# A change to a kernel

A Trainium2 kernel in Tile. Each change is traced through the code before it is run; then its result is given, and at the end why.

## The inputs

From the reference program:

~~~python
kernel_name = 'mk_adj_resnorm_d2_adj_512_871908'
def setup_inputs(seed: int = 0):
    np.random.seed(seed)
    _w = jnp.asarray
    def _rec_inputs():
        import jax
        import jax.numpy as jnp
        _gk = jax.random.key(seed)
        x = -0.001547 + 1.001 * jax.random.normal(jax.random.fold_in(_gk, 1), (128, 128, 512), jnp.float32)
        _a = jax.random.bernoulli(jax.random.fold_in(_gk, 2), 0.0625, (128, 128))
        _a = jnp.logical_or(_a, jnp.swapaxes(_a, -1, -2))
        _a = jnp.logical_or(_a, jnp.eye(128, dtype=bool))
        _af = _a.astype(jnp.float32)
        _af = _af * jax.random.uniform(jax.random.fold_in(_gk, 3), (128, 128), jnp.float32, 0.05, 0.237401)
        adj = _af
        return x, adj
    x, adj = _rec_inputs()
    def _L0_gnn_setup():
        import jax, jax.numpy as jnp
        import numpy as np
        key = jax.random.key(seed)
        k1, k2, k3, k4 = jax.random.split(key, 4)
        B, D, N = (4, 128, 512)
        scale = 1.0 / np.sqrt(2 * D)
        x = jax.random.normal(k1, (B, D, N), dtype=jnp.float32)
        W1 = jax.random.normal(k2, (D, D), dtype=jnp.float32) * scale
        W2 = jax.random.normal(k3, (D, D), dtype=jnp.float32) * scale
        b = jax.random.normal(k4, (D,), dtype=jnp.float32) * scale
        return {'x': x, 'W1': W1, 'W2': W2, 'b': b}
    _L0_gnn_all = _L0_gnn_setup()
    _L0_gnn_in = {k: v for k, v in _L0_gnn_all.items() if k in ('b', )}
    del _L0_gnn_all
    def _L1_gnn_setup():
        import jax, jax.numpy as jnp
        import numpy as np
        B, N, D, H = (16, 1025, 512, 8)
        LN_EPS = 1e-05
        def _make_mask(key, n):
            n_proto = n - 1
            adj = jax.random.bernoulli(key, 0.03, (n_proto, n_proto)).astype(jnp.float32)
            adj = jnp.clip(adj + adj.T + jnp.eye(n_proto, dtype=jnp.float32), 0.0, 1.0)
            mask = jnp.zeros((n, n), dtype=jnp.float32)
            mask = mask.at[0, :].set(1.0).at[:, 0].set(1.0)
            mask = mask.at[1:, 1:].set(adj)
            return mask
        key = jax.random.key(seed)
        ks = jax.random.split(key, 7)
        s = 1.0 / np.sqrt(D)
        return {'x': jax.random.normal(ks[0], (B, N, D), dtype=jnp.float32), 'w_qkv': jax.random.uniform(ks[1], (D, 3 * D), dtype=jnp.float32, minval=-s, maxval=s), 'w_proj': jax.random.uniform(ks[2], (D, D), dtype=jnp.float32, minval=-s, maxval=s), 'b_proj': jnp.zeros((D,), dtype=jnp.float32), 'ln_gamma': jnp.ones((D,), dtype=jnp.float32), 'ln_beta': jnp.zeros((D,), dtype=jnp.float32), 'attn_mask': _make_mask(ks[3], N)}
    _L1_gnn_all = _L1_gnn_setup()
    _L1_gnn_in = {k: v for k, v in _L1_gnn_all.items() if k in ('w_qkv', 'w_proj', 'b_proj', 'ln_gamma', 'ln_beta', )}
    del _L1_gnn_all
    return {
        "x": x,
        "adj": adj,
        "L0_gnn_b": _L0_gnn_in["b"],
        "L1_gnn_w_qkv": _L1_gnn_in["w_qkv"],
        "L1_gnn_w_proj": _L1_gnn_in["w_proj"],
        "L1_gnn_b_proj": _L1_gnn_in["b_proj"],
        "L1_gnn_ln_gamma": _L1_gnn_in["ln_gamma"],
        "L1_gnn_ln_beta": _L1_gnn_in["ln_beta"],
    }
~~~

## The kernel

This version passes the check below.

~~~python
from contextlib import ExitStack
import concourse.bass as bass
import concourse.tile as tile
from concourse import mybir
from concourse.masks import make_identity
from concourse._compat import with_exitstack
FP = mybir.dt.float32
FR = mybir.dt.float32r
I32 = mybir.dt.int32
AF = mybir.ActivationFunctionType
ALU = mybir.AluOpType
AX = mybir.AxisListType
H = 8
EPS = 1e-5
MASKED = -1e30
HIGH = -4096
HALF = 4096.0
@with_exitstack
def tile_adj_resnorm_d2(
    ctx: ExitStack,
    tc: tile.TileContext,
    x: bass.AP,
    adj: bass.AP,
    b0: bass.AP,
    w_qkv: bass.AP,
    w_proj: bass.AP,
    b_proj: bass.AP,
    ln_gamma: bass.AP,
    ln_beta: bass.AP,
    out: bass.AP,
):
    nc = tc.nc
    B, T, D = x.shape
    P = 128
    assert T == P and D == 512 and B % 4 == 0
    G = 4
    NG = B // G
    KC = D // P
    HD = D // H
    HP = H // 2
    scale = HD ** -0.5
    const = ctx.enter_context(tc.tile_pool(name="const", bufs=1))
    xpool = ctx.enter_context(tc.tile_pool(name="xpool", bufs=4))
    group = ctx.enter_context(tc.tile_pool(name="group", bufs=1))
    work = ctx.enter_context(tc.tile_pool(name="work", bufs=2))
    small = ctx.enter_context(tc.tile_pool(name="small", bufs=4))
    dram = ctx.enter_context(tc.tile_pool(name="dram", bufs=16, space=bass.MemoryType.DRAM))
    ps_1 = ctx.enter_context(tc.tile_pool(name="ps_1", bufs=4, space=bass.MemoryType.PSUM))
    ps_2 = ctx.enter_context(tc.tile_pool(name="ps_2", bufs=2, space=bass.MemoryType.PSUM))
    xs, x1s, rms, pa, mv0s, pts, hs = {}, {}, {}, {}, {}, {}, {}
    pps, qkTs, vs, pscs, es, ppts, eTs = {}, {}, {}, {}, {}, {}, {}
    pavs, oTs, xbs, os, sums_of, norms = {}, {}, {}, {}, {}, {}
    def load_x(b):
        xt = xpool.tile([P, D], FP, tag="xt", name=f"xt_{b}")
        nc.sync.dma_start(xt, x[b])
        xs[b] = xt
    adj_sb = work.tile([P, D], FP, tag="xh", name="adj_sb")[:, :P]
    nc.scalar.dma_start(adj_sb, adj)
    b0_sb = const.tile([P, 1], FP, name="b0_sb")
    nc.scalar.dma_start(b0_sb, b0.rearrange("(p o) -> p o", o=1))
    ident = const.tile([P, P], FP, name="ident")
    make_identity(nc, ident)
    adjT_ps = ps_1.tile([P, P], FP, tag="ps1", name="adjT_ps")
    nc.tensor.transpose(adjT_ps, adj_sb, ident)
    adjT = const.tile([P, P], FP, name="adjT")
    nc.vector.tensor_copy(adjT, adjT_ps)
    mask = const.tile([P, P], FP, name="mask")
    nc.vector.tensor_scalar(mask, adj_sb, 0.0, MASKED, op0=ALU.is_equal, op1=ALU.mult)
    mask_b = mask[:, None, :].to_broadcast([P, H, P])
    w_h = const.tile([P, KC, 3 * D], FR, name="w_h")
    w_l = const.tile([P, KC, 3 * D], FR, name="w_l")
    w_d = const.tile([P, KC, 3 * D], FR, name="w_d")
    p_h = const.tile([P, KC, D], FR, name="p_h")
    p_l = const.tile([P, KC, D], FR, name="p_l")
    p_d = const.tile([P, KC, D], FR, name="p_d")
    qkv_forms, proj_forms = (w_h, w_l, w_d), (p_h, p_l, p_d)
    raws = {}
    def part(c):
        if c < KC:
            return w_qkv[c * P : (c + 1) * P, 2 * D :], [w[:, c, 2 * D :] for w in qkv_forms]
        if c >= 3 * KC:
            c -= 3 * KC
            return w_proj[c * P : (c + 1) * P, :], [w[:, c, :] for w in proj_forms]
        n, k = divmod(c - KC, 2)
        cs = slice(k * D + n * P, k * D + (n + 1) * P)
        return w_qkv[:, cs].rearrange("(c p) f -> p c f", p=P), [w[:, :, cs] for w in qkv_forms]
    def shaped(c, t):
        return t.rearrange("p (c f) -> p c f", c=KC) if KC <= c < 3 * KC else t
    def load_w(c):
        if c < 3 * KC:
            raws[c] = work.tile([P, H * P], FP, tag="e", bufs=4, name=f"wraw_{c}")[:, :D]
        else:
            raws[c] = work.tile([P, D], FP, tag="o", bufs=4, name=f"wraw_{c}")
        nc.sync.dma_start(shaped(c, raws[c]), part(c)[0])
    def split_w(c):
        _, (dst_h, dst_l, dst_d) = part(c)
        raw = raws.pop(c)
        wh = work.tile([P, D], FP, tag="xh", name=f"wh_{c}")
        nc.vector.tensor_scalar(wh.bitcast(I32), raw.bitcast(I32), HIGH, None, op0=ALU.bitwise_and)
        nc.scalar.copy(dst_h, shaped(c, wh))
        nc.vector.tensor_tensor(raw, raw, wh, op=ALU.subtract)
        nc.scalar.activation(dst_l, shaped(c, raw), AF.Copy, scale=HALF)
        nc.vector.scalar_tensor_tensor(
            dst_d, shaped(c, wh), -1.0 / HALF, shaped(c, raw), op0=ALU.mult, op1=ALU.add,
        )
    def row(vec):
        return bass.AP(tensor=vec.tensor, offset=vec.offset, ap=[[0, P], [1, D]])
    gamma_sb = const.tile([P, D], FP, name="gamma_sb")
    mhalf = const.tile([P, G], FP, name="mhalf")
    nc.vector.memset(mhalf, -0.5)
    square = const.tile([P, D], mybir.dt.bfloat16, name="square")
    nc.scalar.activation(mhalf, mhalf, AF.Copy)
    def load_gamma():
        nc.sync.dma_start(gamma_sb, row(ln_gamma))
    def conv(b):
        g, i = divmod(b, G)
        if i == 0:
            rms[g] = small.tile([P, G], FP, tag="rm", bufs=2, name=f"rm_{g}")
        pa[b] = ps_1.tile([P, D], FP, tag="ps1", name=f"pa_{b}")
        nc.tensor.matmul(pa[b], adjT, xs[b], start=True, stop=True)
    def conv_max(b):
        g, i = divmod(b, G)
        nc.vector.tensor_reduce(rms[g][:, i : i + 1], pa.pop(b), AX.X, ALU.max)
    def relu_0(b, n):
        g, i = divmod(b, G)
        r = rms[g][:, i : i + n]
        nc.gpsimd.tensor_scalar(r, r, b0_sb, 0.0, op0=ALU.add, op1=ALU.max)
    def add_0(b):
        g, i = divmod(b, G)
        if i == 0:
            mv0s[g] = small.tile([P, G, 3], FP, tag="sum0", bufs=2, name=f"sum0_{g}")
        nc.scalar.activation(
            xs[b], xs[b], AF.Identity, bias=rms[g][:, i : i + 1], accum_out=mv0s[g][:, i, 0:1],
        )
    def stats_0(b):
        g, i = divmod(b, G)
        squares(xs[b], mv0s[g][:, i, :])
    def rstd_0(b, n):
        g, i = divmod(b, G)
        total, ssq, nmean = (mv0s[g][:, i : i + n, k] for k in range(3))
        nc.gpsimd.tensor_scalar(nmean, total, -1.0 / D, None, op0=ALU.mult)
        deviation(ssq, n)
        nc.gpsimd.tensor_tensor(nmean, nmean, ssq, op=ALU.mult)
        for k in range(n):
            norms[b + k, 0] = ssq[:, k : k + 1], nmean[:, k : k + 1]
    def norm_0(b):
        rstd, nm = norms.pop((b, 0))
        nc.scalar.activation(xs[b], xs[b], AF.Identity, bias=nm, scale=rstd)
    def keep_0(b):
        x1s[b] = dram.tile([P, D], FP, tag="x1", name=f"x1_{b}")
        nc.sync.dma_start(x1s[b], xs[b])
    def beta_0(b):
        nc.gpsimd.dma_start(x1s[b], row(ln_beta), accum_op=ALU.add)
    def transpose_x(b):
        g, i = divmod(b, G)
        pts[b] = ps_1.tile([P, KC, P], FP, tag="ps1", name=f"ptx_{b}")
        xt = xs[b]
        for c in range(KC):
            nc.tensor.transpose(pts[b][:, c, :], xt[:, c * P : (c + 1) * P], ident)
    x_forms = [group.tile([P, KC, G, P], FR, name=f"x_{n}") for n in "hld"]
    def split(key, src, dsts):
        fh, fl, fd = dsts
        xh = work.tile([P, KC, P], FP, tag="xh", name=f"xh_{key}")
        nc.vector.tensor_scalar(xh.bitcast(I32), src.bitcast(I32), HIGH, None, op0=ALU.bitwise_and)
        hs[key] = fh, xh
        nc.vector.tensor_tensor(fl, src, xh, op=ALU.subtract)
        nc.vector.scalar_tensor_tensor(
            fd, fl.bitcast(FP), -HALF, xh, op0=ALU.mult, op1=ALU.add,
        )
    def split_x(b):
        split(b, pts.pop(b), [f[:, :, b % G, :] for f in x_forms])
    def split_high(key):
        nc.scalar.copy(*hs.pop(key))
    def product(key, two, terms):
        if two:
            pp = ps_2.tile([P, 2, D], FP, tag="ps2", name=f"pp_{key}")
            pm, pd = pp[:, 0, :], pp[:, 1, :]
        else:
            pm = ps_1.tile([P, D], FP, tag="ps1", name=f"pm_{key}")
            pd = ps_1.tile([P, D], FP, tag="ps1", name=f"pd_{key}")
        for kc in range(KC):
            h, l, _ = terms(kc)
            nc.tensor.matmul(pm, *h, start=(kc == 0), stop=False)
            nc.tensor.matmul(pm, *l, start=False, stop=(kc == KC - 1))
        for kc in range(KC):
            nc.tensor.matmul(pd, *terms(kc)[2], start=(kc == 0), stop=(kc == KC - 1))
        pps[key] = pm, pd
    def dense(g, j, two):
        parts = [*zip(x_forms, qkv_forms)]
        if j < G:
            product((g, j), two, lambda kc: [(f[:, kc, j, :], w[:, kc, 2 * D :]) for f, w in parts])
            return
        c, k = divmod(j - G, 2)
        cs = slice(k * D + c * P, k * D + (c + 1) * P)
        product(
            (g, j), two,
            lambda kc: [(w[:, kc, cs], f[:, kc].rearrange("p g t -> p (g t)")) for f, w in parts],
        )
    def dense_to(g, j):
        if j < G:
            if (g, j) not in vs:
                vs[g, j] = group.tile([P, D], FP, tag="v", bufs=6, name=f"v_{g}_{j}")
            return vs[g, j]
        if g not in qkTs:
            qkTs[g] = group.tile([P, 2 * KC, G, P], FP, tag="qkT", name=f"qkT_{g}")
        c, k = divmod(j - G, 2)
        return qkTs[g][:, k * KC + c].rearrange("p g t -> p (g t)")
    def dense_main(g, j):
        nc.scalar.activation(dense_to(g, j), pps[g, j][0], AF.Copy, scale=1.0 + 1.0 / HALF)
    def dense_rest(g, j):
        dst = dense_to(g, j)
        nc.vector.tensor_tensor(dst, dst, pps.pop((g, j))[1], op=ALU.add)
    def scores(b):
        g, i = divmod(b, G)
        qkT = qkTs[g]
        pscs[b] = psc = ps_2.tile([P, 2, HP, P], FP, tag="ps2", name=f"psc_{b}")
        for hp in range(HP):
            for s in range(2):
                hs = slice(s * HD, (s + 1) * HD)
                nc.tensor.matmul(
                    psc[:, s, hp, :], qkT[hs, hp, i, :], qkT[hs, KC + hp, i, :],
                    start=True, stop=True,
                )
    def masked(b):
        e = work.tile([P, H, P], FP, tag="e", bufs=4, name=f"e_{b}")
        nc.vector.scalar_tensor_tensor(
            e, pscs.pop(b).rearrange("p s a m -> p (s a) m"), scale, mask_b,
            op0=ALU.mult, op1=ALU.add,
        )
        es[b] = e
    def row_max(b):
        nmax = small.tile([P, H], FP, tag="nmax", name=f"nmax_{b}")
        nc.vector.tensor_reduce(nmax, es[b], AX.X, ALU.max, negate=True)
        es[b] = es[b], nmax
    def exps(b):
        e, nmax = es[b]
        sums = small.tile([P, H], FP, tag="sums", name=f"sums_{b}")
        for j in range(H):
            nc.scalar.activation(
                e[:, j, :], e[:, j, :], AF.Exp, bias=nmax[:, j : j + 1],
                accum_out=sums[:, j : j + 1],
            )
        es[b] = e, sums
    def weights(b):
        e, sums = es[b]
        nc.vector.reciprocal(sums, sums)
        nc.vector.tensor_tensor(e, e, sums[:, :, None].to_broadcast([P, H, P]), op=ALU.mult)
    def transpose_e(b):
        e, _ = es.pop(b)
        ppts[b] = ps_2.tile([P, H, P], FP, tag="ps2", name=f"ppt_{b}")
        for j in range(H):
            nc.tensor.transpose(ppts[b][:, j, :], e[:, j, :], ident)
    def weights_T(b):
        eTs[b] = work.tile([P, H, P], FP, tag="eT", bufs=2, name=f"eT_{b}")
        nc.scalar.copy(eTs[b], ppts.pop(b))
    def attend(b):
        g, i = divmod(b, G)
        eT, v = eTs.pop(b), vs.pop((g, i))
        pavs[b] = ps_1.tile([P, HP, P], FP, tag="ps1", name=f"pav_{b}")
        for hp in range(HP):
            for s in range(2):
                h = 2 * hp + s
                nc.tensor.matmul(
                    pavs[b][s * HD : (s + 1) * HD, hp, :], v[:, h * HD : (h + 1) * HD],
                    eT[:, s * HP + hp, :], start=True, stop=True,
                )
    def heads(b):
        n = b - (B - 2 * G)
        if n < 0:
            oTs[b] = [work.tile([P, HP, P], FR, tag=f"o{n}", bufs=1, name=f"o{n}_{b}") for n in "hld"]
        else:
            oTs[b] = [w[:, :, n * P : (n + 1) * P] for w in qkv_forms]
        split(("o", b), pavs.pop(b), oTs[b])
    def residual(b):
        if b < B - 2 * G:
            xbs[b] = work.tile([P, D], FP, tag="xb", bufs=2, name=f"xb_{b}")
        else:
            xbs[b] = xpool.tile([P, D], FP, tag="xt", name=f"xb_{b}")
        nc.sync.dma_start(xbs[b], x1s.pop(b))
    def project(b):
        parts = [*zip(oTs.pop(b), proj_forms)]
        product(("o", b), b % 2 == 0, lambda kc: [(f[:, kc, :], w[:, kc, :]) for f, w in parts])
    def bias(b):
        os[b] = work.tile([P, D], FP, tag="o", bufs=4, name=f"o_{b}")
        nc.sync.dma_start(os[b], row(b_proj))
    def projected_main(b):
        nc.vector.scalar_tensor_tensor(
            os[b], pps["o", b][0], 1.0 + 1.0 / HALF, os[b], op0=ALU.mult, op1=ALU.add,
        )
    def projected_rest(b):
        add_sum(b, 1, pps.pop(("o", b))[1], 1.0, os[b])
    def residual_o(b):
        if b < B - G:
            nc.gpsimd.dma_start(xbs[b], os[b], accum_op=ALU.add)
    def add_sum(b, n, in0, scalar, in1):
        s = sums_of[b, n] = small.tile([P, 3], FP, tag=f"sum{n}", name=f"sum{n}_{b}")
        nc.vector.scalar_tensor_tensor(
            os[b], in0, scalar, in1, op0=ALU.mult, op1=ALU.add, accum_out=s[:, 0:1],
        )
    def squares(x, s):
        nc.scalar.activation(
            square, x, AF.Square, bias=s[:, 0:1], scale=-float(D), accum_out=s[:, 1:2],
        )
    def deviation(s, n):
        nc.gpsimd.tensor_scalar(s, s, float(D) ** -3, EPS, op0=ALU.mult, op1=ALU.add)
        nc.gpsimd.tensor_tensor(s, s, mhalf[:, :n], op=ALU.pow)
    def stats(b, n):
        s = sums_of[b, n]
        squares(os[b], s)
        nc.gpsimd.tensor_scalar(s[:, 2:3], s[:, 0:1], -1.0 / D, None, op0=ALU.mult)
        deviation(s[:, 1:2], 1)
        if n == 2:
            nc.gpsimd.tensor_tensor(s[:, 2:3], s[:, 2:3], s[:, 1:2], op=ALU.mult)
    def norm_1(b):
        o, s, xb = os[b], sums_of.pop((b, 1)), xbs.pop(b)
        if b >= B - G:
            nc.vector.tensor_tensor(xb, xb, o, op=ALU.add)
        nc.vector.scalar_tensor_tensor(
            o, o, s[:, 2:3], gamma_sb, op0=ALU.add, op1=ALU.mult,
        )
        add_sum(b, 2, o, s[:, 1:2], xb)
    def norm_2(b):
        o = os.pop(b)
        s = sums_of.pop((b, 2))
        nc.scalar.activation(o, o, AF.Identity, bias=s[:, 2:3], scale=s[:, 1:2])
        nc.sync.dma_start(out[b], o)
    plan = []
    def at(place, f, *a):
        plan.append((place, len(plan), f, a))
    def weights_step(b, u):
        at(u, transpose_e, b)
        at(u + 1.0, weights_T, b)
        return u + 0.9
    def x_step(b, u):
        at(u, transpose_x, b)
        at(u + 0.5, split_x, b)
        at(u + 3.0, split_high, b)
        return u + 0.45
    def scores_step(b, u):
        at(u, scores, b)
        at(u + 1.0, masked, b)
        return u + 1.0
    def attend_step(b, u, ready):
        at(u, attend, b)
        at(max(u + 1.0, ready), heads, b)
        at(max(u + 1.0, ready) + 0.8, split_high, ("o", b))
        return u + 1.0
    def conv_step(b, u):
        at(u, conv, b)
        at(u + 1.0, conv_max, b)
        return u + 0.9
    def dense_step(g, j, u, two):
        at(u, dense, g, j, two)
        at(u + 1.9, dense_main, g, j)
        at(u + 2.8, dense_rest, g, j)
        return u + 2.8
    def project_step(b, u):
        at(u - 5.0, bias, b)
        at(u, project, b)
        at(u + 1.9, projected_main, b)
        at(u + 2.8, projected_rest, b)
        return u + 2.8
    def normed(b, u, v, w, z):
        at(u - 9.0, residual, b)
        at(u - 3.0, residual_o, b)
        at(u, stats, b, 1)
        at(v, norm_1, b)
        at(w, stats, b, 2)
        at(z, norm_2, b)
    def layer_0(b, u, adds, norms):
        at(u, relu_0, b, 2)
        for i in range(2):
            at(adds + 0.9 * i, add_0, b + i)
            at(adds + 1.8 + 0.9 * i, stats_0, b + i)
        at(adds + 3.7, rstd_0, b, 2)
        for i in range(2):
            at(norms + 1.5 * i, norm_0, b + i)
            at(norms + 1.0 + 1.5 * i, keep_0, b + i)
            at(norms + 25.0 + 1.5 * i, beta_0, b + i)
    def first_pair(g, t):
        last, now, nxt = (g - 1) * G, g * G, (g + 1) * G
        u = t
        if g:
            for i in range(2):
                u = weights_step(last + i, u)
        for i in range(2):
            u = x_step(nxt + i, u)
        for i in range(2):
            at(u + 0.5, load_x, nxt + G + i) if g + 2 < NG else None
        for i in range(2):
            u = scores_step(now + i, u)
        if g:
            for i in range(2):
                u = attend_step(last + i, u, u + 1.0 + 5.3 * i)
        for i in range(2):
            u = dense_step(g, 2 + i, u, i == 1)
            if g:
                u = project_step(last + i, u)
        return u
    def second_pair(g, t):
        last, now, nxt = (g - 1) * G, g * G, (g + 1) * G
        u = t
        if g:
            for i in range(2, 4):
                u = weights_step(last + i, u)
        for i in range(2, 4):
            u = x_step(nxt + i, u)
        for i in range(2, 4):
            at(u + 0.5, load_x, nxt + G + i) if g + 2 < NG else None
        for i in range(2, 4):
            u = scores_step(now + i, u)
        if g:
            for i in range(2, 4):
                u = attend_step(last + i, u, u + 1.0 + (0.0, 7.1 if g + 2 < NG else 5.3)[i - 2])
        return u
    def dense_phase(g, t):
        last, far = (g - 2) * G, (g + 1) * G
        u = t
        def convs(i, u):
            if far < B:
                for k in range(i, i + 2):
                    u = conv_step(far + k, u)
            return u
        if g:
            u = convs(0, u)
        for n in range(2 * KC):
            if g == 0 and n in (2, 4):
                u = convs(n - 2, u)
            u = dense_step(g, G + n, u, n % 2 == 0 or n == 1 and g > 1)
            if n < 2 and g > 1:
                u = project_step(last + 2 + n, u)
            if n == 1 and g:
                u = convs(2, u)
        if g < NG - 1:
            for i in range(2):
                u = dense_step(g, i, u, i == 0)
        return u
    for b in range(G):
        at(-20, load_x, b)
        u = -15 + 1.75 * b
        at(u, conv, b)
        at(u + 1.8, conv_max, b)
        at(u + 2.5, relu_0, b, 1)
        at(u + 2.9, add_0, b)
        at(u + 3.6, stats_0, b)
        at(u + 4.5, rstd_0, b, 1)
        at(u + 6.0, norm_0, b)
        at(u + 7.0, keep_0, b)
        at(30.0 + b, beta_0, b)
        at(u + 7.0, transpose_x, b)
        at(u + 8.2 + 0.2 * b, split_x, b)
        at(u + 8.5 + 0.2 * b, split_high, b)
        at(u + 9.0, load_x, G + b)
    order = [*range(KC, 3 * KC), *range(KC), *range(3 * KC, 4 * KC)]
    places = [-7.5, -6.9, -4.5, 2.0, 5.0, 8.0, 11.0, 14.0, 17.0, 19.0, 21.0, 23.0, 56.0, 62.0, 68.0, 74.0]
    for n, (c, place) in enumerate(zip(order, places)):
        at(places[n - 4] + 0.1 if n >= 4 else -19, load_w, c)
        at(place, split_w, c)
    at(25.0, load_gamma)
    layer_0(G, 12.0, 13.0, 19.0)
    layer_0(G + 2, 19.0, 20.0, 34.0)
    t = dense_phase(0, 0.0)
    for g in range(NG - 1):
        last, far = (g - 1) * G, (g + 2) * G
        u = first_pair(g, t)
        u = second_pair(g, u)
        for i in range(G):
            at(t + (8.7, 13.5, 29.5, 34.0)[i], row_max, g * G + i)
            at(t + (10.3, 15.5, 30.5, 36.0)[i], exps, g * G + i)
            at(t + (24.0, 30.0, 42.0, 46.0)[i], weights, g * G + i)
        if g:
            normed(last, t + 22.0, t + 31.5, t + 35.5, t + 39.5)
            normed(last + 1, t + 31.0, t + 39.5, t + 43.0, t + 47.0)
            normed(last + 2, t + 45.0, t + 48.5, t + 52.0, t + 56.0)
            normed(last + 3, t + 52.0, t + 56.0, t + 60.0, t + 66.0)
        if far < B:
            for i, places in enumerate(((30.5, 39.5, 53.0), (43.0, 46.0, 66.5)) if g else ((16.0, 17.0, 24.0), (23.0, 24.0, 34.0))):
                layer_0(far + 2 * i, *(t + p for p in places))
        t = dense_phase(g + 1, u)
    g = NG - 1
    last, now = (g - 1) * G, g * G
    u = t
    def finish_step(b, u):
        at(u - 12.0, residual, b)
        at(u + 4.0, residual_o, b)
        at(u + 5.6, stats, b, 1)
        at(u + 8.5, norm_1, b)
        at(u + 12.0, stats, b, 2)
        at(u + 16.5, norm_2, b)
        return project_step(b, u)
    def finish_step(b, u):
        at(u - 12.0, residual, b)
        at(u + 4.0, residual_o, b)
        at(u + 5.6, stats, b, 1)
        at(u + 8.5, norm_1, b)
        at(u + 12.0, stats, b, 2)
        at(u + 16.5, norm_2, b)
        return project_step(b, u)
    for p in (0, 2):
        for i in (p, p + 1):
            u = weights_step(last + i, u)
        for i in (p, p + 1):
            u = scores_step(now + i, u)
        for i in (p, p + 1):
            u = attend_step(last + i, u, 0.0)
        for i in (p, p + 1):
            u = dense_step(g, i, u, i % 2 == 0)
            u = finish_step(last + i, u)
    for i in range(4):
        v = t + (6.0, 9.0, 22.0, 25.0)[i]
        at(v, row_max, now + i)
        at(v + 1.0, exps, now + i)
        at(v + 5.0, weights, now + i)
    for p in (0, 2):
        for i in (p, p + 1):
            u = weights_step(now + i, u)
        for i in (p, p + 1):
            u = attend_step(now + i, u, 0.0)
        if p == 0:
            u = finish_step(now, u)
            u = finish_step(now + 1, u)
    u = finish_step(now + 2, u)
    u = finish_step(now + 3, u)
    def run(steps, engines):
        with tc.manual_schedule(engines=engines):
            for _, _, f, a in steps:
                f(*a)
    plan.sort(key=lambda p: p[:2])
    run([p for p in plan if p[0] < 0], None)
    run([p for p in plan if p[0] >= 0], {mybir.EngineType.PE, mybir.EngineType.Activation})
_INS = [
    "x", "adj", "L0_gnn_b", "L1_gnn_w_qkv", "L1_gnn_w_proj", "L1_gnn_b_proj",
    "L1_gnn_ln_gamma", "L1_gnn_ln_beta",
]
def kernel(**inputs):
    import numpy as _np
    import concourse.bacc as _bacc
    import concourse.tile as _tile
    from concourse.bass_utils import run_bass_kernel_spmd as _run
    nc = _bacc.Bacc("TRN2", target_bir_lowering=False, num_devices=1)
    arrays, args = {}, []
    for name in _INS:
        a = _np.ascontiguousarray(inputs[name])
        arrays[f"in_{name}_dram"] = a
        args.append(nc.dram_tensor(f"in_{name}_dram", a.shape, mybir.dt.from_np(a.dtype), kind="ExternalInput").ap())
    args.append(nc.dram_tensor("out_dram", inputs["x"].shape, FP, kind="ExternalOutput").ap())
    with _tile.TileContext(nc) as tc:
        tile_adj_resnorm_d2(tc, *args)
    r = _run(nc, [arrays], core_ids=[0])
    return r.results[0]["out_dram"]
~~~

## The check

Each version is built for the chip and then run in the instruction-level simulator with its race detector on. The run must end, and the outputs must be finite and agree with the reference within bounds. A version can fail by a data race, a semaphore race, a deadlock, NaN or inf, wrong values, a read of memory that it has not written, or a refusal by the build. The simulator fills memory that was never written with NaN and refuses most reads of bytes that still belong to an earlier tile. Tile gives a tile its slot at its first write; tiles of one tag take their slots in the order in which the code first writes them, while other ready work may be reordered; a deadlock over slots is found when the kernel is built.

## Change 1, to the kernel above

~~~diff
--- before.py
+++ after.py
@@ -7,6 +7,7 @@
 FP = mybir.dt.float32
 FR = mybir.dt.float32r
 I32 = mybir.dt.int32
+U16 = mybir.dt.uint16
 AF = mybir.ActivationFunctionType
 ALU = mybir.AluOpType
 AX = mybir.AxisListType
@@ -48,7 +49,7 @@
     ps_1 = ctx.enter_context(tc.tile_pool(name="ps_1", bufs=4, space=bass.MemoryType.PSUM))
     ps_2 = ctx.enter_context(tc.tile_pool(name="ps_2", bufs=2, space=bass.MemoryType.PSUM))
     xs, x1s, rms, pa, mv0s, pts, hs = {}, {}, {}, {}, {}, {}, {}
-    pps, qkTs, vs, pscs, es, ppts, eTs = {}, {}, {}, {}, {}, {}, {}
+    pps, qkTs, vs, pscs, es, rows, eTs = {}, {}, {}, {}, {}, {}, {}
     pavs, oTs, xbs, os, sums_of, norms = {}, {}, {}, {}, {}, {}
     def load_x(b):
         xt = xpool.tile([P, D], FP, tag="xt", name=f"xt_{b}")
@@ -199,7 +200,7 @@
     def dense_to(g, j):
         if j < G:
             if (g, j) not in vs:
-                vs[g, j] = group.tile([P, D], FP, tag="v", bufs=6, name=f"v_{g}_{j}")
+                vs[g, j] = group.tile([P, D], FP, tag="v", bufs=4, name=f"v_{g}_{j}")
             return vs[g, j]
         if g not in qkTs:
             qkTs[g] = group.tile([P, 2 * KC, G, P], FP, tag="qkT", name=f"qkT_{g}")
@@ -245,14 +246,20 @@
         e, sums = es[b]
         nc.vector.reciprocal(sums, sums)
         nc.vector.tensor_tensor(e, e, sums[:, :, None].to_broadcast([P, H, P]), op=ALU.mult)
-    def transpose_e(b):
+    def halves(b):
         e, _ = es.pop(b)
-        ppts[b] = ps_2.tile([P, H, P], FP, tag="ps2", name=f"ppt_{b}")
-        for j in range(H):
-            nc.tensor.transpose(ppts[b][:, j, :], e[:, j, :], ident)
+        planes = work.tile([P, 2, H * P], U16, tag="planes", bufs=1, name=f"planes_{b}")
+        nc.scalar.copy(
+            planes, e.rearrange("p h m -> p (h m)").bitcast(U16).rearrange("p (m s) -> p s m", s=2),
+        )
+        rows[b] = dram.tile([P, 2, H * P], U16, tag="rows", bufs=8, name=f"rows_{b}")
+        nc.sync.dma_start(rows[b], planes)
     def weights_T(b):
         eTs[b] = work.tile([P, H, P], FP, tag="eT", bufs=2, name=f"eT_{b}")
-        nc.scalar.copy(eTs[b], ppts.pop(b))
+        nc.sync.dma_start_transpose(
+            eTs[b].rearrange("p h n -> p (h n)").bitcast(U16).rearrange("p (h r) -> p h r", h=H),
+            rows.pop(b).rearrange("n s m -> (n s) m"),
+        )
     def attend(b):
         g, i = divmod(b, G)
         eT, v = eTs.pop(b), vs.pop((g, i))
@@ -277,9 +284,9 @@
         else:
             xbs[b] = xpool.tile([P, D], FP, tag="xt", name=f"xb_{b}")
         nc.sync.dma_start(xbs[b], x1s.pop(b))
-    def project(b):
+    def project(b, two):
         parts = [*zip(oTs.pop(b), proj_forms)]
-        product(("o", b), b % 2 == 0, lambda kc: [(f[:, kc, :], w[:, kc, :]) for f, w in parts])
+        product(("o", b), two, lambda kc: [(f[:, kc, :], w[:, kc, :]) for f, w in parts])
     def bias(b):
         os[b] = work.tile([P, D], FP, tag="o", bufs=4, name=f"o_{b}")
         nc.sync.dma_start(os[b], row(b_proj))
@@ -327,10 +334,6 @@
     plan = []
     def at(place, f, *a):
         plan.append((place, len(plan), f, a))
-    def weights_step(b, u):
-        at(u, transpose_e, b)
-        at(u + 1.0, weights_T, b)
-        return u + 0.9
     def x_step(b, u):
         at(u, transpose_x, b)
         at(u + 0.5, split_x, b)
@@ -344,7 +347,7 @@
         at(u, attend, b)
         at(max(u + 1.0, ready), heads, b)
         at(max(u + 1.0, ready) + 0.8, split_high, ("o", b))
-        return u + 1.0
+        return u + 0.9
     def conv_step(b, u):
         at(u, conv, b)
         at(u + 1.0, conv_max, b)
@@ -354,15 +357,15 @@
         at(u + 1.9, dense_main, g, j)
         at(u + 2.8, dense_rest, g, j)
         return u + 2.8
-    def project_step(b, u):
+    def project_step(b, u, two):
         at(u - 5.0, bias, b)
-        at(u, project, b)
+        at(u, project, b, two)
         at(u + 1.9, projected_main, b)
         at(u + 2.8, projected_rest, b)
         return u + 2.8
     def normed(b, u, v, w, z):
         at(u - 9.0, residual, b)
-        at(u - 3.0, residual_o, b)
+        at(u - 2.0, residual_o, b)
         at(u, stats, b, 1)
         at(v, norm_1, b)
         at(w, stats, b, 2)
@@ -377,63 +380,52 @@
             at(norms + 1.5 * i, norm_0, b + i)
             at(norms + 1.0 + 1.5 * i, keep_0, b + i)
             at(norms + 25.0 + 1.5 * i, beta_0, b + i)
-    def first_pair(g, t):
-        last, now, nxt = (g - 1) * G, g * G, (g + 1) * G
-        u = t
+    def softmax(b, u, v, w):
+        at(u, row_max, b)
+        at(u + 1.0, exps, b)
+        at(v, weights, b)
+        at(w, halves, b)
+    def pair(g, i, u):
+        for k in (i, i + 1):
+            u = scores_step(g * G + k, u)
         if g:
+            for k in range(2):
+                u = attend_step((g - 1) * G + i + k, u, u + (0.0, 9.4 if i and g < NG - 1 else 6.6)[k])
+        return u
+    def attention(g, t):
+        last, nxt = (g - 1) * G, (g + 1) * G
+        u = pair(g, 0, t)
+        for i in range(2):
+            u = dense_step(g, i, u, True)
+            if g:
+                u = project_step(last + i, u, False)
+        u = pair(g, 2, u)
+        if g < NG - 1:
             for i in range(2):
-                u = weights_step(last + i, u)
-        for i in range(2):
-            u = x_step(nxt + i, u)
-        for i in range(2):
-            at(u + 0.5, load_x, nxt + G + i) if g + 2 < NG else None
-        for i in range(2):
-            u = scores_step(now + i, u)
+                u = x_step(nxt + i, u)
+                at(u, load_x, nxt + G + i) if g + 2 < NG else None
+        for i in range(2, 4):
+            u = dense_step(g, i, u, True)
+        if g < NG - 1:
+            for i in range(2, 4):
+                u = x_step(nxt + i, u)
+                at(u, load_x, nxt + G + i) if g + 2 < NG else None
         if g:
+            u = project_step(last + 2, u, False)
+        if g + 2 < NG:
             for i in range(2):
-                u = attend_step(last + i, u, u + 1.0 + 5.3 * i)
-        for i in range(2):
-            u = dense_step(g, 2 + i, u, i == 1)
-            if g:
-                u = project_step(last + i, u)
-        return u
-    def second_pair(g, t):
-        last, now, nxt = (g - 1) * G, g * G, (g + 1) * G
-        u = t
+                u = conv_step(nxt + G + i, u)
         if g:
-            for i in range(2, 4):
-                u = weights_step(last + i, u)
-        for i in range(2, 4):
-            u = x_step(nxt + i, u)
-        for i in range(2, 4):
-            at(u + 0.5, load_x, nxt + G + i) if g + 2 < NG else None
-        for i in range(2, 4):
-            u = scores_step(now + i, u)
-        if g:
-            for i in range(2, 4):
-                u = attend_step(last + i, u, u + 1.0 + (0.0, 7.1 if g + 2 < NG else 5.3)[i - 2])
+            u = project_step(last + 3, u, True)
         return u
     def dense_phase(g, t):
-        last, far = (g - 2) * G, (g + 1) * G
+        far = (g + 1) * G
         u = t
-        def convs(i, u):
-            if far < B:
-                for k in range(i, i + 2):
+        for n in range(2 * KC):
+            u = dense_step(g, G + n, u, n % 2 == 0)
+            if n in ((1, 3) if g == 0 else (1,)) and far < B:
+                for k in range(n - 1 if g == 0 else 2, n + 1 if g == 0 else 4):
                     u = conv_step(far + k, u)
-            return u
-        if g:
-            u = convs(0, u)
-        for n in range(2 * KC):
-            if g == 0 and n in (2, 4):
-                u = convs(n - 2, u)
-            u = dense_step(g, G + n, u, n % 2 == 0 or n == 1 and g > 1)
-            if n < 2 and g > 1:
-                u = project_step(last + 2 + n, u)
-            if n == 1 and g:
-                u = convs(2, u)
-        if g < NG - 1:
-            for i in range(2):
-                u = dense_step(g, i, u, i == 0)
         return u
     for b in range(G):
         at(-20, load_x, b)
@@ -457,70 +449,55 @@
         at(places[n - 4] + 0.1 if n >= 4 else -19, load_w, c)
         at(place, split_w, c)
     at(25.0, load_gamma)
-    layer_0(G, 12.0, 13.0, 19.0)
-    layer_0(G + 2, 19.0, 20.0, 34.0)
     t = dense_phase(0, 0.0)
+    layer_0(G, 12.0, 13.0, 18.0)
+    layer_0(G + 2, 20.0, 21.0, 27.0)
     for g in range(NG - 1):
-        last, far = (g - 1) * G, (g + 2) * G
-        u = first_pair(g, t)
-        u = second_pair(g, u)
-        for i in range(G):
-            at(t + (8.7, 13.5, 29.5, 34.0)[i], row_max, g * G + i)
-            at(t + (10.3, 15.5, 30.5, 36.0)[i], exps, g * G + i)
-            at(t + (24.0, 30.0, 42.0, 46.0)[i], weights, g * G + i)
+        last, now, far = (g - 1) * G, g * G, (g + 2) * G
+        u = attention(g, t)
+        softmax(now, t + 4.5, t + 12.0, t + 15.5)
+        softmax(now + 1, t + 9.5, t + 17.0, t + 19.0)
+        d = 0.0 if g else -5.6
+        softmax(now + 2, t + d + 21.0, t + d + 33.0, t + d + 36.0)
+        softmax(now + 3, t + d + 26.0, t + d + 38.0, t + d + 41.0)
+        for i in range(2):
+            at(t + (19.6, 22.0)[i], weights_T, now + i)
+            at(u + 27.0 + (3.0, 5.0)[i], weights_T, now + 2 + i)
         if g:
-            normed(last, t + 22.0, t + 31.5, t + 35.5, t + 39.5)
-            normed(last + 1, t + 31.0, t + 39.5, t + 43.0, t + 47.0)
-            normed(last + 2, t + 45.0, t + 48.5, t + 52.0, t + 56.0)
-            normed(last + 3, t + 52.0, t + 56.0, t + 60.0, t + 66.0)
+            normed(last, t + 16.5, t + 20.0, t + 24.0, t + 28.0)
+            normed(last + 1, t + 20.0, t + 24.0, t + 28.0, t + 32.0)
+            normed(last + 2, t + 33.5, t + 38.0, t + 42.0, t + 46.0)
+            normed(last + 3, t + 37.0, t + 42.0, t + 46.0, t + 50.0)
+        v = dense_phase(g + 1, u)
         if far < B:
-            for i, places in enumerate(((30.5, 39.5, 53.0), (43.0, 46.0, 66.5)) if g else ((16.0, 17.0, 24.0), (23.0, 24.0, 34.0))):
-                layer_0(far + 2 * i, *(t + p for p in places))
-        t = dense_phase(g + 1, u)
+            layer_0(far, u + 9.0, u + 11.0, u + 20.0)
+            layer_0(far + 2, u + 17.0, u + 18.0, u + 28.0)
+        t = v
     g = NG - 1
     last, now = (g - 1) * G, g * G
-    u = t
-    def finish_step(b, u):
+    def finish_step(b, u, two):
         at(u - 12.0, residual, b)
         at(u + 4.0, residual_o, b)
         at(u + 5.6, stats, b, 1)
         at(u + 8.5, norm_1, b)
         at(u + 12.0, stats, b, 2)
         at(u + 16.5, norm_2, b)
-        return project_step(b, u)
-    def finish_step(b, u):
-        at(u - 12.0, residual, b)
-        at(u + 4.0, residual_o, b)
-        at(u + 5.6, stats, b, 1)
-        at(u + 8.5, norm_1, b)
-        at(u + 12.0, stats, b, 2)
-        at(u + 16.5, norm_2, b)
-        return project_step(b, u)
+        return project_step(b, u, two)
+    u = t
+    for p in (0, 2):
+        u = pair(g, p, u)
+        for i in (p, p + 1):
+            u = dense_step(g, i, u, True)
+            u = finish_step(last + i, u, i == p + 1)
+    for i in range(4):
+        v = t + (4.5, 9.5, 20.0, 25.0)[i]
+        softmax(now + i, v, v + 5.0, v + 7.0)
+        at(v + 9.0, weights_T, now + i)
     for p in (0, 2):
         for i in (p, p + 1):
-            u = weights_step(last + i, u)
+            u = attend_step(now + i, u, u + 3.0 * (i - p))
         for i in (p, p + 1):
-            u = scores_step(now + i, u)
-        for i in (p, p + 1):
-            u = attend_step(last + i, u, 0.0)
-        for i in (p, p + 1):
-            u = dense_step(g, i, u, i % 2 == 0)
-            u = finish_step(last + i, u)
-    for i in range(4):
-        v = t + (6.0, 9.0, 22.0, 25.0)[i]
-        at(v, row_max, now + i)
-        at(v + 1.0, exps, now + i)
-        at(v + 5.0, weights, now + i)
-    for p in (0, 2):
-        for i in (p, p + 1):
-            u = weights_step(now + i, u)
-        for i in (p, p + 1):
-            u = attend_step(now + i, u, 0.0)
-        if p == 0:
-            u = finish_step(now, u)
-            u = finish_step(now + 1, u)
-    u = finish_step(now + 2, u)
-    u = finish_step(now + 3, u)
+            u = finish_step(now + i, u, i == p + 1)
     def run(steps, engines):
         with tc.manual_schedule(engines=engines):
             for _, _, f, a in steps:
~~~

### Trace

1. Hunks in order.
- `U16` is added; dict `ppts` becomes `rows`.
- Tag "v": bufs 6 to 4.
- `transpose_e` (PE, a "ps2" tile) becomes `halves`: an ACT copy into `planes` (bufs=1, uint16) and a DMA to DRAM `rows` (bufs=8). `weights_T` becomes a DMA transpose on SP into `eT` (bufs=2).
- `project` and `project_step` take `two`, choosing "ps1" or "ps2".
- `weights_step` goes; `attend_step` returns `u + 0.9`; `residual_o` moves to `u - 2.0`.
- `pair` and `attention` replace `first_pair` and `second_pair`. `dense_phase` loses its V and project steps. All places in the main loop and tail are redone.

2. Do the halves return to their places? `e` as uint16 is [128, 2048], viewed "p (m s) -> p s m". So `planes[n, s, h*128+k]` is half s of `e[n, h, k]`. Values up to 65535 are exact in the fp32 of ScalarE. `rows` viewed "(n s) m" is [256, 1024]; its transpose has r = 2n+s innermost, and the destination is [128, 8, 256]. So `eT[k, h, n]` = `e[n, h, k]`, as `attend` expects. The transpose is on SP, with a 2-byte dtype, 256 source rows (a multiple of 16) and an SBUF destination. The Trainium skill on DMA names these conditions, and warns of two transposing streams; only SP transposes here. The builder's own check of uint16 and of the 3-D destination is not printed.

3. Space: `planes` is 2·1024·2 = 4096 bytes per partition; "v" gives back 2·2048 = 4096. The sum is unchanged.

4. Do four "v" slots suffice? In `attention(g)`, `pair(g, 0, t)` attends last+0 and last+1 before `dense(g,0)` and `dense(g,1)`. `pair(g, 2, u)` attends last+2 and last+3 before `dense(g,2)` and `dense(g,3)`. Each new V follows the pop of an old one on PE, so four hold.

5. `eT`, two slots. With u the end of `attention(g)`, `weights_T` of now+2 and now+3 stand at u+30 and u+32. `dense_phase` takes 8·2.8 + 1.8 = 24.2, so attends of now and now+1 stand at u+26.2 and u+27.1, earlier. In the tail, `weights_T(now)` is at t+13.5 while `attend(last+2)` is at t+17. That DMA is on SP, and the manual order covers only PE and Activation, so it can be held until PE frees a slot; no later-placed PE step is held by it.

6. Projection weights: t after `dense_phase(0)` is 22.4+3.6 = 26.0. `attention(0)` adds 18.8 (44.8), and `dense_phase(1)` adds 24.2 (69.0). `project(0)` stands at 69.0+6.6 = 75.6, past the last `split_w` at 74.0. The V columns split at 17 to 23 precede `dense(0,0)` at 28.0.

7. Places for a middle trip, 1 <= g < NG-1 (NG = 32), from t:
- scores 0 and 1.0; attends 2.0 and 2.9; u = 3.8.
- dense 3.8, project 6.6, dense 9.4, project 12.2; u = 15.0.
- scores 15.0 and 16.0; u = 17.0.
- `attend(last+2)` 17.0: heads 18.0, `split_high` 18.8.
- `attend(last+3)` 17.9: ready 17.9+9.4 = 27.3, so heads 27.3 and `split_high` 28.1; u = 18.8.
- x_steps 18.8 and 19.25: `split_x` 19.3 and 19.75, `split_high` 21.8 and 22.25; u = 19.7.
- dense(g,2) 19.7, dense(g,3) 22.5; u = 25.3.
- x_steps 25.3 and 25.75: `split_x` 25.8 and 26.25, `split_high` 28.3 and 28.75.

8. Tag "xh" comes from `work` with bufs=2. In `split`, DVE writes `xh`, and `hs[key] = fh, xh` keeps it for `nc.scalar.copy(*hs.pop(key))`. Its slot is free only after that ACT copy. Near 18 to 22: heads(last+2) takes a slot at 18.0, freed at 18.8; x at 19.3 and 19.75 take two, freed at 21.8 and 22.25. The ACT copies come in tile order, so this stretch runs.

9. Does 25.8 to 28.8 run as well? First writes of "xh": x(nxt+2) at 25.8, x(nxt+3) at 26.25, the heads tile of last+3 at 27.3. The first two fill both slots. The third needs the slot of nxt+2, freed by `split_high(nxt+2)` at 28.3, or that of nxt+3, freed at 28.75. The ACT order is `split_high(("o", last+3))` at 28.1, then 28.3, then 28.75. The copy at 28.1 reads the third tile, which DVE cannot write until the copy at 28.3 has run. That copy stands behind the one at 28.1.

10. Can anything reorder this? `run([p for p in plan if p[0] >= 0], {mybir.EngineType.PE, mybir.EngineType.Activation})` fixes ACT order, and `plan.sort(key=lambda p: p[:2])` puts 28.1 first by a margin of 0.2. DVE may be reordered, but tiles of one tag are first written in code order, so the heads tile cannot overtake the x tiles. Nor can it take a third slot. The cycle is ACT copy o(last+3), DVE mask of heads(last+3), release of x(nxt+2), ACT copy x(nxt+2), back to the first by ACT order.

11. Was the order different before? In `second_pair` the x_steps stood at t'+1.8 and 2.25 with copies at 4.8 and 5.25, while heads(last+2) stood at 5.7 and heads(last+3) at 13.8. No heads tile fell between a `split_x` and its copy, so the old places held. Moving the second x pair behind the V products, with 9.4 as the delay, creates the interleave.

12. First occurrence: g = 1, since g = 0 has no attends. Trip 0 has x copies in order and passes.

13. Remaining places: "ps1" has `pav(last+1)` held from 2.9 to 9.5, beside pm and pd of `project(last, False)` at 6.6, three of four slots. `planes` with one slot waits only for its DMA on SP.

14. Weighing: data layout, space, V slots and `eT` hold on the printed lines. The "xh" cycle at t+28.1 of g = 1 depends on no timing and should be found when the schedule is built. The DMA transpose's unseen acceptance is the lesser risk. The forecast is a deadlock over slots.

Verdict before the run: it deadlocks (chance of passing: 5 in 100).

### Result

The version deadlocked.

~~~text
DeadlockException: Deadlock detected!
Tile xt_16_1768 (needed by I-1769, InstDMACopy from kernel.py::56) is waiting for a slot of tag 'xt' of pool 'xpool' (bufs=4); all of that tag's slots are held by xt_12_1152, xt_13_1165, xt_14_1244, xt_15_1259.
Tile xb_4_1636 (needed by I-1637, InstDMACopy from kernel.py::286) is waiting for a slot of tag 'xb' of pool 'work' (bufs=2); all of that tag's slots are held by xb_2_1236, xb_3_1302.
Tile xh_('o', 3)_1291 (needed by I-1292, InstTensorScalarPtr from kernel.py::165) is waiting for a slot of tag 'xh' of pool 'work' (bufs=2); all of that tag's slots are held by xh_10_1251, xh_11_1275.
Tile o_5_1634 (needed by I-1635, InstDMACopy from kernel.py::292) is waiting for a slot of tag 'o' of pool 'work' (bufs=4); all of that tag's slots are held by o_1_1018, o_2_1194, o_3_1255, o_4_1555.
If the tiles on a line above must be live at the same time, raise bufs= for their tag or give some of them another tag.
  line 524, in kernel: with _tile.TileContext(nc) as tc:
~~~

## Trying a fix

Step 9 found it: xh_('o', 3) waits for xh_10 and xh_11, whose copies follow its own on ACT. `x_step` must free them before `heads` at 27.3. In the tail, too, a copy stands too late: `split_high` of now+1 at t+34.7, after `project` at t+34.6.

~~~diff
--- before.py
+++ after.py
@@ -338,5 +338,5 @@
         at(u, transpose_x, b)
         at(u + 0.5, split_x, b)
-        at(u + 3.0, split_high, b)
+        at(u + 1.2, split_high, b)
         return u + 0.45
     def scores_step(b, u):
@@ -347,5 +347,5 @@
         at(u, attend, b)
         at(max(u + 1.0, ready), heads, b)
-        at(max(u + 1.0, ready) + 0.8, split_high, ("o", b))
+        at(max(u + 1.0, ready) + 0.5, split_high, ("o", b))
         return u + 0.9
     def conv_step(b, u):
~~~

The x copies move to 26.5 and 26.95, before `heads` at 27.3, which still follows `project` of last+2 at 26.2. The other waits named should clear with the cycle. With 0.5, the tail copies stand at 31.5 and 34.4, before their projections at 31.8 and 34.6. No space changes. What remains is mainly the DMA transpose, whose acceptance by builder and simulator is unseen, and some other slot order; a pass is likelier than not. Chance of passing: 72 in 100.

The patched version passed the check.

The run confirms that the patched version builds and passes; it was not run on a chip. The patch cures the deadlock and keeps every part of the change. Only the edit to 1.2 breaks the cycle by places: with 0.5 alone, the copy at 27.8 still precedes 28.3. It gives up later places for the x copies. The limit that the try set, before `heads` at 27.3, is stricter than needed: one freed slot suffices, so it is enough that the copy of nxt+2 stands before that of ("o", last+3) on ACT. The tail slip stood at now+3 as well, t+42.1 after t+42.0, and 0.5 mends both. A third place had it too, which the try did not name: in trip 0 `split_high` of 6 and 7 stood at t+19.1 and t+19.55, after `dense(1, 4)` at t+18.8, which reads what they write. The edit to 1.2 moves them to t+17.3 and t+17.75 and mends that. Neither hunk was run alone.

## Why change 1 failed

The rule: a slot frees only after its last reader, and in the failing version that reader stood behind the waiting tile's reader in a fixed engine order. It comes from the code and Tile's slot order. Before change 1, no `heads` tile fell between a `split_x` and its copy.

The tail fault and the one in trip 0 need another rule: plan order is program order, so a read placed before the write that feeds it takes the old bytes. In the tail `project` would take for h what the `w_h` columns held before. In trip 0 `dense(1, 4)` would take for batches 6 and 7 the h of batches 2 and 3. The recount shows this; no run showed either alone, since the deadlock stopped the build first.

On a chip. The build stops while the instructions are being ordered, so no program exists and nothing reaches a chip.

The trace in hindsight. Step 9 decided it, step 10 closed the cycle and step 12 named the trip. The last sentence of step 12 is false, though: the copies of trip 0 form no cycle over slots, but two of them stand after `dense(1, 4)`, so the values would have been wrong. The last clause of step 5 needs a limit: `attend(now)`, at t+30, does wait for that DMA, but no PE step up to the one that frees the slot does. Step 2 rested on the unprinted builder check of the uint16 transpose, and step 5 on SP being free to hold its DMA. The patched version keeps `halves`, the transpose, `planes` and the four "v" slots, so its pass settles those doubts in the simulator. The trace named no second fault: step 13 took up the remaining places without the order of `split_high` and `project` in the tail, or of `split_high` and `dense(1, 4)` in trip 0.

To carry over. When a change moves steps whose tiles are read on an engine kept in manual order, list for each shared tag the first writes and the releasing reads by place. Check that no tile beyond `bufs` has its own reader placed, on that engine, before the read that frees its slot. Check also, in the tail as in the loop, that each write is placed before the read it feeds.
